# A change to a kernel

A Trainium2 kernel in raw Bass. Each change is traced through the code before it is run; then its result is given, and at the end why.

## The inputs

The reference program's inputs, by name, type and shape:

~~~text
x: float32 [32, 128, 128]
ctx_1024: float32 [32, 77, 128]
g_xattn: float32 [1]
g_ffn: float32 [1]
L0_xattn_w_q: float32 [128, 128]
L0_xattn_w_k: float32 [128, 128]
L0_xattn_w_v: float32 [128, 128]
L0_xattn_w_o: float32 [128, 128]
L0_ffn_sW1: float32 [1, 128, 512]
L0_ffn_sb1: float32 [1, 512]
L0_ffn_sW2: float32 [1, 512, 128]
L0_ffn_sb2: float32 [1, 128]
L0_ffn_rW1: float32 [15, 128, 256]
L0_ffn_rb1: float32 [15, 256]
L0_ffn_rW2: float32 [15, 256, 128]
L0_ffn_rb2: float32 [15, 128]
L0_ffn_gW: float32 [128, 15]
L0_ffn_gb: float32 [15]
~~~

## The kernel

This version passes the check below. Parts that the changes do not touch are left out, as marked.

~~~python
import math
from contextlib import ExitStack
import concourse.bass as bass
from concourse import mybir
P = 128
F32 = mybir.dt.float32
F32R = mybir.dt.float32r
I32 = mybir.dt.int32
U32 = mybir.dt.uint32
ALU = mybir.AluOpType
ACT = mybir.ActivationFunctionType
AX = mybir.AxisListType
EPS = 1e-5
def flamingo_kernel(nc, x, ctxT, g_xattn, g_ffn, wqT, wkT, wvT, woT, w1_chunks, b1_cols, sW2, w2_experts, b2, sb2,
                    gW, gb, ident, picks, consts, out):
    B, S, D = x.shape
    KP = ctxT.shape[1] // B
    KV = KP - 1
    H, DK = 16, 8
# ... lines 20 to 25 left out
    GB = 4
    NG = B // GB
    GT = GB * S
    GK = GB * KP
    EP = gW.shape[1]
    E = EP - 1
    NCH = w1_chunks.shape[1]
    CR, CS = 2, 4
    K = 3
    SCALE = float(DK) ** -0.5
    HALF = NG // 2
    BT = HALF * GT
    BLK = 256
    BC = BLK // P
    NX = NY = 4
    NF = BT * K // BLK
    NT = E + 1
    NB = NF + NT // 2
    NU = 2 * NB
    NW = NT // 2
    SLOTS = NF + NT
    PAIRED = NX - 1
# ... lines 48 to 70 stand in the diff
        return n * (2 * 16 if r == PAIRED else 16)
    def wholes(u):
        return u + 1 - (u + 1) // NX
    with ExitStack() as ctx:
        def sb(name, shape, dt=F32):
            return ctx.enter_context(nc.sbuf_tensor(name, shape, dt))
        def sem(name):
            return ctx.enter_context(nc.semaphore(name))
        x_all = sb("x_all", [P, B, D])
        xn2_all = sb("xn2_all", [P, B, D])
        w2_all = sb("w2_all", [P, E * CR * P])
# ... lines 82 to 87 left out
        w1 = sb("w1", [P, 2, NCH, P], F32R)
# ... lines 89 to 92 left out
        gw_sb = sb("gw_sb", [P, EP])
        gb_bc = sb("gb_bc", [P, E])
        con = sb("con", [P, consts.shape[1]])
        after = con[:, 0:P]
        expert_rows = con[0:EP, P:2 * P]
# ... lines 98 to 111 stand in the diff
        ident_r = sb("ident_r", [P, P], F32R)
        half_pow = sb("half_pow", [P, GB])
# ... lines 114 to 116 left out
        zeros = sb("zeros", [P, 4 * D])
# ... lines 118 to 126 left out
        pair_w1 = sb("pair_w1", [P, 2, CR, P])
# ... lines 128 to 130 left out
        oT = sb("oT", [P, 2, 2 * S])
# ... lines 132 to 134 left out
        x2T = sb("x2T", [P, GT])
# ... lines 136 to 142 left out
        picked = sb("picked", [P, GB, K, E])
        chosen = sb("chosen", [P, 2, GB + 1, EP], F32R)
        seen = sb("seen", [P, 2, EP], F32R)
        placed = sb("placed", [P, GB, K, E])
# ... lines 147 to 161 stand in the diff
        s_hi, s_lo = ([k_flat[:, 2 * m * GT + r * GT:2 * m * GT + (r + 1) * GT] for r in range(2)] for m in range(2))
        picks_raw = xn2_all[KS:KT, 0:10, :].rearrange("p t d -> p (t d)")[:, 0:HQ * GK]
        picks_r = w1_ring[KS:KT].rearrange("p r m c f -> p (r m c f)")[:, 0:HQ * GK]
        w1_now = [w1_ring[:, r] for r in range(PAIRED)]
# ... lines 166 to 168 left out
        x_rows = [raw_flat[:, r * BLK:(r + 1) * BLK].rearrange("p (c d) -> p c d", c=BC) for r in range(NX)]
# ... lines 170 to 172 left out
        y_rows = [y_flat[:, r * BLK:(r + 1) * BLK].rearrange("p (c d) -> p c d", c=BC) for r in range(NY)]
# ... lines 174 to 176 left out
        GBACK = GB * K * D
        back_k = k_flat[:, 4 * GT:4 * GT + 5 * GBACK].bitcast(F32)
        back_q = q_stack[:].bitcast(F32).rearrange("p u g t -> p (u g t)")
        back = [b.rearrange("p (m d) -> p m d", m=GB * K) for b in [v_flat[:, r * GBACK:(r + 1) * GBACK] for r in range(2)]
# ... lines 181 to 183 left out
        psum = ctx.enter_context(nc.psum_tensor("psum", [P, 8, 512], F32))
# ... lines 185 to 203 left out
        rows_in = [sem(f"rows{r}_in") for r in range(NX)]
        w2_in = sem("w2_in")
        pair_w1_in = sem("pair_w1_in")
        rows_out = [sem(f"rows{r}_out") for r in range(NY)]
        back_in = [sem(f"back{j}_in") for j in range(NG - 1)]
        last_in = [sem(f"last{b}_in") for b in range(GB)]
        pads_in = [sem(f"pads{h}_in") for h in range(2)]
        spare_in = sem("spare_in")
# ... lines 212 to 217 left out
        pads_ready = sem("pads_ready")
# ... lines 219 to 254 left out
        t1_done = sem("t1_done")
# ... lines 256 to 278 left out
        counted = sem("counted")
        counts_out = sem("counts_out")
        expanded = sem("expanded")
        back_step = sem("back_step")
        filled_step = sem("filled_step")
# ... lines 284 to 293 stand in the diff
        xs_lo_ready = sem("xs_lo_ready")
        l1_done = sem("l1_done")
# ... lines 296 to 323 left out
        def _(sp):
# ... lines 325 to 369 left out
            def load_w1(p):
# ... lines 371 to 373 left out
                sp.dma_start(w_raw[:, p % 2, 0:ends - p * 4, :], w1_chunks[:, p * 4:ends, :]).then_inc(w_raw_in[p % 2], 16)
            pad_words = {}
            def pad_rows(h, e):
                if e % 2 == 0:
                    pad_words[h, e // 2] = sp.value_load(pad_pair[0:1, h * EP // 2 + e // 2:h * EP // 2 + e // 2 + 1], min_val=0, max_val=(1 << 24) - 1)
# ... lines 379 to 405 stand in the diff
                    sp.wait_ge(q_done, NG)
                    sp.wait_ge(v_done, NG)
                    sp.wait_ge(k_sent, NG * 16)
                part = slice(i * E * CR * P // 3, (i + 1) * E * CR * P // 3)
                sp.dma_start(w2_all[:, part], w2_experts[:, part]).then_inc(w2_in, 16)
# ... lines 411 to 451 left out
            for dst, src in ((gb_bc[:], gb.rearrange("(a e) -> a e", a=1).partition_broadcast(P)),
                             (sb2_bc[:], sb2.partition_broadcast(P)), (gw_sb[:], gW), (con[:], consts), (b1c[:], b1_cols),
                             (w2_shared[:], sW2.rearrange("(c p) d -> p c d", p=P))):
                sp.dma_start(dst, src).then_inc(moe_in, 16)
# ... lines 456 to 464 stand in the diff
                    sp.wait_ge(s_done, t * HG)
                if (t - 2) % 3 == 0 and 2 <= (t - 2) // 3 + 1 < PIECES:
# ... lines 467 to 473 left out
                    load_ctx(g + 3)
                if o == 2 and g + 2 < NG:
# ... lines 476 to 483 stand in the diff
                    sp.wait_ge(pads_ready, 1)
                    for e in range(EP // 2) if t == 27 else range(EP // 2, E):
# ... lines 486 to 513 stand in the diff
                sp.wait_ge(combined, (j + 1) * K)
                sp.dma_start(out[j * GB:(j + 1) * GB, :, :].rearrange("b t d -> t b d"), x_all[:, j * GB:(j + 1) * GB, :]).then_inc(out_done, 16)
            for b in range(GB):
                sp.wait_ge(combined, (NG - 1) * K + (b + 1) * K)
                sp.dma_start(out[B - GB + b, :, :], x_all[:, B - GB + b, :]).then_inc(out_done, 16)
            sp.wait_ge(out_done, (NG - 1 + GB) * 16)
        @block.gpsimd
        def _(pool):
            pool.memset(half_pow[:], -0.5)
            pool.memset(pad_count[:], 0.0)
            pool.memset(zeros[:], 0.0).then_inc(zeroed, 1)
# ... lines 525 to 542 left out
            def scatter(r, first, end):
                half = r // HALF
# ... lines 545 to 592 left out
            def gather(n):
                j, m = divmod(n, GB * K)
                half = j // HALF
                if n == 0:
# ... lines 597 to 610 stand in the diff
            while given < len(later):
# ... lines 612 to 627 left out
        def _(act):
# ... lines 629 to 747 left out
            def lead_rows(u):
                act.wait_ge(turned, u + 1)
                if u >= 2:
                    act.wait_ge(l1_done, (u - 1) * CR)
                nc.scalar.activation(xs_hi[u % 2], psum[:, u % 2, 0:BLK], ACT.Copy).then_inc(xs_hi_ready, 1)
            experts_of = {}
# ... lines 754 to 767 stand in the diff
                for c in range(CR):
                    act.wait_ge(l1_done, u * CR + c + 1)
                    for i, e in enumerate(of):
# ... lines 771 to 788 stand in the diff
            nc.scalar.activation(gelu_probe[:], tanh_g[:], ACT.Gelu)
            for u in range(NU):
                gelu(u)
                if u == 0:
                    onT_leaves(B - 1)
                if 4 <= u < 6:
# ... lines 795 to 809 stand in the diff
                    act.wait_ge(s_l1, (j - 1) * CS)
                nc.scalar.activation(s_hi[j % 2], psum[:, j % 2, :], ACT.Copy).then_inc(s_hi_ready, 1)
            def gelu_shared(j):
                if j >= 2:
                    act.wait_ge(s_l2, j - 1)
                elif j == 0:
                    act.wait_ge(y_ready, NU)
# ... lines 817 to 823 stand in the diff
            lead_shared(0)
# ... lines 825 to 832 left out
        def _(dve):
# ... lines 834 to 911 left out
            def indices(r):
# ... lines 913 to 917 left out
                at = (r - NG + 2) * GB
# ... lines 919 to 931 left out
            def rows(r):
# ... lines 933 to 948 left out
            def gates_of(first, end, exps):
# ... lines 950 to 954 left out
                dve.wait_ge(gate_step, first * 3 + 2)
                nc.vector.scalar_tensor_tensor(gate_of[:, first * GB:end * GB, :], exps[:, :, E:E + K], tanh_g[:, 1:2],
                                               inverse[:, 0:n].unsqueeze(2).broadcast_to([P, n, K]), ALU.mult, ALU.mult).then_inc(gate_step, 1)
            def table(h, step):
                ps = table_ps
                if step == 0:
                    dve.wait_ge(counted, h + 1)
                    nc.vector.tensor_tensor(pad_count[:, 0:E], ps[0:1, 16:16 + E], expert_base[0:1, :], ALU.subtract).then_inc(pads_counted, 1)
                    dve.wait_ge(pads_counted, h + 1)
                    by_pair = pad_count[:].rearrange("a (w k) -> a w k", k=2)
                    nc.vector.scalar_tensor_tensor(pad_pair[:, h * EP // 2:(h + 1) * EP // 2], by_pair[:, :, 1], float(AREA), by_pair[:, :, 0], ALU.mult, ALU.add
                                                   ).then_inc(pads_ready, 1)
                    nc.vector.tensor_copy(counts[:], ps[0:EP, 0:2]).then_inc(counts_out, 1)
                elif step == 1:
# ... lines 969 to 999 stand in the diff
                    dve.wait_ge(l1_done, (u - 1) * CR)
                    nc.vector.tensor_copy(xs_whole, psum[:, u % 2, 0:BLK]).then_inc(xs_lo_ready, 1)
                    return
# ... lines 1003 to 1027 stand in the diff
                    ins = nc.vector.tensor_tensor(y_rows[u % NY][:, i * size:(i + 1) * size, :], got[:, i * size:(i + 1) * size, :],
                                                  b2_all[:, bass.ds(e * D, D)].unsqueeze(1).broadcast_to([P, size, P]), ALU.add)
                ins.then_inc(y_ready, 1)
            heads = v_pad[:].rearrange("p u (s c) -> p u s c", c=VP)
            def ones(u):
                dve.wait_ge(v_zeroed, 2 * u + 1)
                nc.vector.memset(heads[:, u, :, 2 * DK:2 * DK + 1], 1.0)
                nc.vector.memset(heads[:, u, :, VP // 2 + DK + 1:VP // 2 + DK + 2], 1.0).then_inc(v_zeroed, 1)
                dve.wait_ge(v_zeroed, 2 * u + 2)
# ... lines 1037 to 1056 left out
            for t in range(B):
# ... lines 1058 to 1109 left out
                if t == 3:
                    dve.wait_ge(moe_in, MOE_IN)
                    dve.wait_ge(zeroed, 2)
                    nc.vector.tensor_copy(after_r[:], after)
# ... lines 1114 to 1138 stand in the diff
                dve.wait_ge(sb2_scaled, 1)
                group = x_all[:, j * GB:(j + 1) * GB, :]
                nc.vector.tensor_tensor(group, group, sb2_bc[:].unsqueeze(1).broadcast_to([P, GB, D]), ALU.add).then_inc(base_added, 1)
            def combine_last(b):
                j, t = NG - 1, B - GB + b
                dve.wait_ge(last_in[b], K * 16)
# ... lines 1145 to 1147 left out
                for k in range(K):
                    if k >= 1:
                        dve.wait_ge(combined, j * K + b * K + k)
                    nc.vector.scalar_tensor_tensor(x_all[:, t, :], back[j][:, k * GB + b, :], gate_of[:, t, k:k + 1], x_all[:, t, :],
                                                   ALU.mult, ALU.add).then_inc(combined, 1)
# ... lines 1153 to 1172 left out
            for u in range(NU):
# ... lines 1174 to 1199 left out
                if u == 13:
                    place(NG - 1)
                    rows(NG - 1)
                if u == 14:
# ... lines 1204 to 1215 stand in the diff
            def add_shared(j):
                dve.wait_ge(s_l2, j + 1)
# ... lines 1218 to 1220 left out
                nc.vector.tensor_tensor(mixed, psum[:, 4 + j % 2 * 2, :].rearrange("p (b d) -> p b d", b=GB), xn2_all[:, group, :], ALU.add).then_inc(s_mixed, 1)
# ... lines 1222 to 1224 left out
                nc.vector.scalar_tensor_tensor(x_all[:, group, :], mixed, tanh_g[:, 1:2], x_all[:, group, :], ALU.mult, ALU.add).then_inc(s_added, 1)
# ... lines 1226 to 1239 left out
        def _(pe):
# ... lines 1241 to 1359 left out
            def ranks(r):
# ... lines 1361 to 1363 left out
                of = chosen[:, r % 2, 0:GB].rearrange("p b e -> p (b e)")
                ps = rank_ps(r)
# ... lines 1366 to 1371 left out
            def table(h, step):
                ps = table_ps
                if step == 0:
                    pe.wait_ge(route_step, (HALF * (h + 1) - 1) * ROUTE + 8)
                    nc.tensor.matmul(ps[0:2, 16:16 + EP], ones_r[:, 0:2], seen[:, h, :], start=True, stop=True)
                    nc.tensor.matmul(ps[0:EP, 0:2], seen[:, h, :], ones_r[:, 0:2], start=True, stop=True).then_inc(counted, 1)
                elif step == 1:
                    pe.wait_ge(counts_out, h + 1)
# ... lines 1380 to 1403 stand in the diff
            pe.wait_ge(ident_in, 16)
# ... lines 1405 to 1422 left out
            def layer1(u):
# ... lines 1424 to 1426 left out
                else:
                    pe.wait_ge(staged, wholes(u))
                for c in range(CR):
                    if u >= 1:
                        pe.wait_ge(gelu_done, (u - 1) * CR + c + 1)
                    ps = psum[:, 2 + c, 0:BLK]
                    if paired(u):
                        for i in range(2):
                            ins = nc.tensor.matmul(ps[:, i * P:(i + 1) * P], pair_w1[:, i, c, :], xs_whole[:, i * P:(i + 1) * P], start=True, stop=True)
                        ins.then_inc(l1_done, 1)
                        continue
                    nc.tensor.matmul(ps, w1_now[u % NX][:, 0, c, :], xs_hi[u % 2], start=True, stop=False)
                    nc.tensor.matmul(ps, w1_now[u % NX][:, 0, c, :], xs_lo[u % 2], start=False, stop=False)
# ... lines 1440 to 1461 stand in the diff
                g, o = divmod(t, GB)
                ahead = g + 2 < NG
                if t + 1 < B:
# ... lines 1465 to 1546 left out
            def layer1_shared(j):
                pe.wait_ge(s_lo_ready, j + 1)
                for c in range(CS):
# ... lines 1550 to 1553 left out
                    ps = psum[:, (2, 3, 5, 7)[c], :]
# ... lines 1555 to 1579 left out
def kernel(**inputs):
# ... lines 1581 to 1583 left out
    data = {k.replace("L0_xattn_", "").replace("L0_ffn_", ""): np.asarray(v) for k, v in inputs.items()}
# ... lines 1585 to 1590 left out
    experts = data["gW"].shape[1]
# ... lines 1592 to 1597 left out
    rows = np.arange(P)
# ... lines 1599 to 1601 left out
    half = data["x"].shape[0] * data["x"].shape[1] // 2
    size = 256
    per = half // size
    whole, units = half * 3 // size, experts + 1
    real = rows < experts * per
    after = rows[:, None] < rows[None]
    expert_rows = (rows[:, None] == rows[None] // per) & real[None] & (rows[:, None] < experts)
    area = 4096
# ... lines 1610 to 1624 stand in the diff
        a = np.ascontiguousarray(data[name])
        arrays[f"in_{name}"] = a
        args.append(nc.dram_tensor(f"in_{name}", a.shape, mybir.dt.from_np(a.dtype), kind="ExternalInput").ap())
    shape = data["x"].shape
# ... lines 1629 to 1632 left out
~~~

## The check

Each version is built for the chip and then run in the instruction-level simulator with its race detector on. The run must end, and the outputs must be finite and agree with the reference within bounds. A version can fail by a data race, a semaphore race, a deadlock, NaN or inf, wrong values, a read of memory that it has not written, or a refusal by the build. The simulator fills memory that was never written with NaN and refuses most reads of bytes that still belong to an earlier tile.

## Change 1, to the kernel above

~~~diff
--- before.py
+++ after.py
@@ -48,23 +48,20 @@
     assert NF == (NX - 1) * NW and NB % NX == 0
     AREA = 4096
     SPARE = (E - 1) * AREA + BT + 2 * BLK
-    LEAST = BT * K // P
-    UNITS = LEAST + NT
     HALF_ROWS = (E + 1) * AREA
-    OUT_CODES = 128
-    UNIT_CODES = HALF_ROWS // P
-    WHOLE_BOUND = "whole blocks are counted in pairs of units"
-    OUT_BOUND = "results are stored to UNITS and their spares, which OUT_CODES exceeds"
-    assert UNITS + E // 2 * BC + NT <= OUT_CODES
+    EXPERT_BOUND = "a slot holds one of the experts"
+    WORD_BOUND = "codes are at most 8 bits each, three to a word"
+    PAIR_BOUND = "codes of units are at most 9 bits each, two to a word"
     VP = 64
     ROUTE = 8
-    TABLE = 7
+    BACK = 14
+    TABLE = 6
     PIECES = -(-NCH // 4)
     TABLE_AT = HALF * GB + 9
     xd = [nc.dram_tensor(f"rows_by_expert{h}", [HALF_ROWS, D], F32) for h in range(2)]
     qd = nc.dram_tensor("q_split", [2, P, 2, GT], F32)
     kd = nc.dram_tensor("k_split", [2, P, 2, GK], F32)
-    yd = [nc.dram_tensor(f"outs_by_unit{h}", [(OUT_CODES + 1) * P, D], F32) for h in range(2)]
+    yd = [nc.dram_tensor(f"outs_by_block{h}", [NB * BLK, D], F32) for h in range(2)]
     def paired(u):
         return u % NX == PAIRED
     def rounds(r, n):
@@ -98,14 +95,15 @@
         at = 2 * P
         expert_iota = con[:, at:at + E]
         expert_base = con[:, at + E:at + 2 * E]
-        before = con[:, at + 2 * E:at + 3 * E]
-        at += 3 * E
+        at += 2 * E
+        before_rows, through_rows, own_rows, before_units = (con[:, at + i * E:at + (i + 1) * E] for i in range(4))
+        at += 4 * E
         floors = con[:, at:at + 2]
-        pair_vals, unit_vals, expert_vals, one_col = (con[:, at + 2 + i:at + 3 + i] for i in range(4))
-        at += 6
+        pair_vals, unit_vals, expert_vals, odd_unit = ([con[:, at + 2 + i:at + 3 + i] for i in n] for n in (range(3), range(3, 5), range(5, 10), range(10, 11)))
+        at += 13
         slot_iota = con[:, at:at + SLOTS]
         unit_iota = con[:, at + SLOTS:at + SLOTS + NT]
-        spare_outs = con[0:1, at + SLOTS + NT:at + 2 * SLOTS + NT]
+        spare_words = con[0:1, at + SLOTS + NT:at + SLOTS + NT + 3]
         after_r = sb("after_r", [P, P], F32R)
         ones_r = sb("ones_r", [P, P], F32R)
         ident_sb = sb("ident_sb", [P, P])
@@ -147,15 +145,16 @@
         row_of = sb("row_of", [P, NG, GB * K], I32)
         gate_of = sb("gate_of", [P, B, K])
         counts = sb("counts", [EP, 2])
-        filled = sb("filled", [P, 4])
-        slot_of = sb("slot_of", [P, 4])
-        block_at = sb("block_at", [P, SLOTS + NT])
-        block_free = sb("block_free", [1, SLOTS])
-        block_table = sb("block_table", [1, 2 * NW, 3, NX + 1], I32)
+        filled = sb("filled", [P, 3])
+        slot_of = sb("slot_of", [P, 3])
+        block_at = sb("block_at", [P, SLOTS])
+        unit_at = sb("unit_at", [P, NT])
+        block_words = sb("block_words", [1, 2 * NW, 3], I32)
         pad_count = sb("pad_count", [1, EP])
         pad_pair = sb("pad_pair", [1, EP], I32)
-        moved = sb("moved", [P, 2, E])
-        where = x2T[:, 0:GB * HALF // 2 * K * E].rearrange("p (t k e) -> p t k e", k=K, e=E)
+        moved = sb("moved", [P, 2, 3, E])
+        where, past = (m.rearrange("p (t k e) -> p t k e", k=K, e=E) for m in (x2T[:, 0:GB * HALF // 2 * K * E],
+                                                                              oT[:].rearrange("p u t -> p (u t)")[:, 0:GB * HALF // 2 * K * E]))
         move = placed[:].rearrange("p b k e -> p (b k e)")[:, 0:GB * HALF // 2 * K].rearrange("p (t k) -> p t k", k=K)
         back_row = sb("back_row", [P, NG, GB * K], I32)
         k_flat = k_heads[:].rearrange("p u g h b k -> p (u g h b k)")
@@ -284,10 +283,10 @@
         filled_out = sem("filled_out")
         slotted = sem("slotted")
         slot_out = sem("slot_out")
+        unit_found = sem("unit_found")
         at_ready = sem("at_ready")
         table_done = sem("table_done")
         table_ready = sem("table_ready")
-        code_step = sem("code_step")
         staged = sem("staged")
         turned = sem("turned")
         xs_hi_ready = sem("xs_hi_ready")
@@ -379,27 +378,35 @@
                 word = pad_words[h, e // 2]
                 count = word % AREA if e % 2 == 0 else word // AREA
                 sp.dma_start(xd[h][bass.ds(count + e * AREA, P), :], zeros[:, 0:D]).then_inc(pads_in[h], 16)
-            codes = {}
+            words, unit_pairs, experts = {}, {}, {}
             def load_rows(u):
                 half, v = divmod(u, NB)
                 if v == 0:
                     sp.wait_ge(table_ready, TABLE * (half + 1))
                     sp.wait_ge(scattered[half], HALF * GB * K * 16)
                     sp.wait_ge(pads_in[half], E * 16)
-                    sp.wait_ge(spare_in, 4 * 16)
+                    sp.wait_ge(spare_in, 2 * 16)
                 if u == 0:
                     sp.wait_ge(w1_ready, PIECES)
                 if v % NX == 0:
-                    _, codes[u // NX] = nc.values_load_multi_w_load_instructions(block_table[0:1, u // NX, 0:2, :], engines=[mybir.EngineType.SP],
-                                                                                 min_val=0, max_val=UNIT_CODES - 1)
+                    _, (words[u // NX], pairs, experts[u // NX]) = nc.values_load_multi_w_load_instructions(
+                        block_words[0:1, u // NX, :], engines=[mybir.EngineType.SP], min_val=0, max_val=(1 << 24) - 1, skip_runtime_bounds_check_because=WORD_BOUND)
+                    unit_pairs[u // NX] = nc.s_assert_within(pairs, 0, (1 << 18) - 1, skip_runtime_bounds_check_because=PAIR_BOUND)
                 if u >= NX:
                     sp.wait_ge(turned, u - NX + 1)
                 if not paired(u):
-                    code = nc.s_assert_within(codes[u // NX][v % NX], 0, UNIT_CODES // 2 - 1, skip_runtime_bounds_check_because=WHOLE_BOUND)
+                    word = words[u // NX]
+                    code = word % 256 if v % NX == 0 else word // (1 << 8) % 256 if v % NX == 1 else word // (1 << 16)
                     sp.dma_start(x_rows[u % NX], xd[half][bass.ds(code * BLK, BLK), :].rearrange("(p c) d -> p c d", c=BC)).then_inc(rows_in[u % NX], 16)
                     return
+                for code, i in ((unit_pairs[u // NX] % 512, 0), (unit_pairs[u // NX] // 512, 1)):
+                    sp.dma_start(x_rows[PAIRED][:, i, :], xd[half][bass.ds(code * P, P), :]).then_inc(rows_in[PAIRED], 16)
+            def load_pair_w1(q):
+                if q >= 1:
+                    sp.wait_ge(l1_done, q * NX * CR)
                 for i in range(2):
-                    sp.dma_start(x_rows[PAIRED][:, i, :], xd[half][bass.ds(codes[u // NX][PAIRED + i] * P, P), :]).then_inc(rows_in[PAIRED], 16)
+                    e = nc.s_assert_within(experts[q] // (1 << 4 * (PAIRED + i)) % 16, 0, E - 1, skip_runtime_bounds_check_because=EXPERT_BOUND)
+                    sp.dma_start(pair_w1[:, i], w1_chunks[:, bass.ds(e * CR + CS, CR), :]).then_inc(pair_w1_in, 16)
             def load_w2(i):
                 if i == 0:
                     sp.wait_ge(xT_done, NG)
@@ -456,9 +463,6 @@
             for h in range(2):
                 sp.dma_start(xd[h][SPARE:SPARE + BLK, :].rearrange("(p c) d -> p (c d)", c=BC), zeros[:, 0:BC * D]
                              ).then_inc(spare_in, 16)
-            def clear_outs(h):
-                sp.dma_start(yd[h][LEAST * P:UNITS * P, :].rearrange("(p c) d -> p c d", p=P), zeros[:, 0:D].unsqueeze(1).broadcast_to([P, NT, D])
-                             ).then_inc(spare_in, 16)
             for t in range(B):
                 g, o = divmod(t, GB)
                 if t >= 1:
@@ -476,8 +480,6 @@
                     send_q(g + 2)
                 if o == 3 and g + 2 < NG:
                     send_k(g + 2)
-                if t == 8 or t == 12:
-                    clear_outs(t // 4 - 2)
                 if 25 <= t < 28:
                     load_w2(t - 25)
                 if t == 27 or t == 29:
@@ -486,28 +488,27 @@
                         pad_rows(0, e)
             for u in range(NX):
                 load_rows(u)
+            load_pair_w1(0)
             sp.wait_ge(av_done, B - 1)
             sp.dma_start(b2_all, b2.partition_broadcast(P)).then_inc(b2_in, 16)
-            def out_at(u, i=0):
-                return nc.s_assert_within(codes[u // NX][NX + 1 + u % NX + i], 0, OUT_CODES - 1, skip_runtime_bounds_check_because=OUT_BOUND) * P
             def store_rows(u):
-                half = u // NB
+                half, v = divmod(u, NB)
                 sp.wait_ge(y_ready, u + 1)
-                if not paired(u):
-                    sp.dma_start(yd[half][bass.ds(out_at(u), BLK), :].rearrange("(p c) d -> p c d", c=BC), y_rows[u % NY]).then_inc(rows_out[u % NY], 16)
-                    return
-                for i in range(2):
-                    sp.dma_start(yd[half][bass.ds(out_at(u, i), P), :], y_rows[PAIRED][:, i, :]).then_inc(rows_out[PAIRED], 16)
+                at = (NF + v // NX if paired(u) else v - v // NX) * BLK
+                dst = yd[half][at:at + BLK, :].rearrange("(c p) d -> p c d" if paired(u) else "(p c) d -> p c d", c=BC)
+                sp.dma_start(dst, y_rows[u % NY]).then_inc(rows_out[u % NY], 16)
             for u in range(NX, NU):
                 if u == NX:
                     load_rows(u)
                     load_rows(u + 1)
                 if u + 2 < NU:
                     load_rows(u + 2)
+                if u % NX == 2:
+                    load_pair_w1(u // NX)
                 store_rows(u - NY)
-                if 20 <= u < 30:
+                if 17 <= u < 17 + E:
                     sp.wait_ge(pads_ready, 2)
-                    pad_rows(1, u - 20)
+                    pad_rows(1, u - 17)
             for u in range(NU - NY, NU):
                 store_rows(u)
             for j in range(NG - 1):
@@ -597,14 +598,14 @@
                     pool.wait_ge(st_done, B * HG)
                     pool.wait_ge(av_done, B)
                 if n % (HALF * GB * K) == 0:
-                    pool.wait_ge(back_step, half * 8 + 8)
+                    pool.wait_ge(back_step, (half + 1) * BACK)
                     for q in range(NY):
-                        pool.wait_ge(rows_out[q], rounds(q, NW * (half + 1)))
+                        pool.wait_ge(rows_out[q], 16 * NW * (half + 1))
                 if j < NG - 1:
                     k, b = divmod(m, GB)
                 else:
                     b, k = divmod(m, K)
-                nc.gpsimd.indirect_dma_start(back[j][:, k * GB + b, :], None, yd[half][0:UNITS * P, :],
+                nc.gpsimd.indirect_dma_start(back[j][:, k * GB + b, :], None, yd[half][:, :],
                                              bass.IndirectOffsetOnAxis(ap=back_row[:, j, b * K + k:b * K + k + 1], axis=0)).then_inc(back_in[j] if j < NG - 1 else last_in[b], 16)
             later = [(NG - 3, m) for m in range(1, GB * K)] + [(r, m) for r in (NG - 2, NG - 1) for m in range(GB * K)]
             given = u = 0
@@ -754,14 +755,13 @@
             def read_experts(q):
                 if q % NW == 0:
                     act.wait_ge(table_ready, TABLE * (q // NW + 1))
-                _, experts_of[q] = nc.values_load_multi_w_load_instructions(block_table[0:1, q, 2, :], engines=[mybir.EngineType.Activation],
-                                                                            min_val=0, max_val=E - 1)
-            def load_pair_w1(q):
-                for i in range(2):
-                    act.dma_start(pair_w1[:, i], w1_chunks[:, bass.ds(experts_of[q][PAIRED + i] * CR + CS, CR), :]).then_inc(pair_w1_in, 16)
+                _, (experts_of[q],) = nc.values_load_multi_w_load_instructions(block_words[0:1, q, 2:3], engines=[mybir.EngineType.Activation],
+                                                                               min_val=0, max_val=(1 << 20) - 1, skip_runtime_bounds_check_because=EXPERT_BOUND)
+            def expert(u, i=0):
+                return nc.s_assert_within(experts_of[u // NX] // (1 << 4 * (u % NX + i)) % 16, 0, E - 1, skip_runtime_bounds_check_because=EXPERT_BOUND)
             def gelu(u):
                 half, v = divmod(u, NB)
-                of = experts_of[u // NX][v % NX:v % NX + 2 if paired(u) else v % NX + 1]
+                of = [expert(u, i) for i in range(2 if paired(u) else 1)]
                 size = BLK // len(of)
                 if u >= 2:
                     act.wait_ge(l2_done, u - 1)
@@ -771,18 +771,10 @@
                         ins = nc.scalar.activation(hid[u % 2][:, c, i * size:(i + 1) * size], psum[:, 2 + c, i * size:(i + 1) * size], ACT.Gelu,
                                                    bias=b1c[:, bass.ds(e * CR + (CS + c), 1)])
                     ins.then_inc(gelu_done, 1)
-            pad_words = {}
-            def pad_rows(h, e):
-                if e % 2 == 0:
-                    pad_words[h, e // 2] = act.value_load(pad_pair[0:1, h * EP // 2 + e // 2:h * EP // 2 + e // 2 + 1], min_val=0, max_val=(1 << 24) - 1)
-                word = pad_words[h, e // 2]
-                count = word % AREA if e % 2 == 0 else word // AREA
-                act.dma_start(xd[h][bass.ds(count + e * AREA, P), :], zeros[:, 0:D]).then_inc(pads_in[h], 16)
             x2T_leaves(NG - 2)
             lead_rows(0)
             lead_rows(1)
             read_experts(0)
-            load_pair_w1(0)
             onT_leaves(B - 2)
             oT_leaves(B - 1)
             act.wait_ge(tanh_done, 1)
@@ -795,15 +787,10 @@
                     apply2(NG - 1, (u - 4) * 2, (u - 3) * 2)
                 if u == 7:
                     x2T_leaves(NG - 1)
-                if u == 18:
-                    act.wait_ge(pads_ready, 2)
-                if u in (18, 20, 22, 24, 26):
-                    pad_rows(1, 10 + (u - 18) // 2)
                 if u + 2 < NU and not paired(u + 2):
                     lead_rows(u + 2)
-                if paired(u) and u + 1 < NU:
+                if u % NX == 1 and u + NX < NU:
                     read_experts(u // NX + 1)
-                    load_pair_w1(u // NX + 1)
             def lead_shared(j):
                 act.wait_ge(s_turned, j + 1)
                 if j >= 2:
@@ -817,7 +804,7 @@
                 else:
                     act.wait_ge(l2_done, NU)
                     for r in range(NY):
-                        act.wait_ge(rows_out[r], rounds(r, 2 * NW))
+                        act.wait_ge(rows_out[r], 16 * 2 * NW)
                 for c in range(CS):
                     act.wait_ge(s_l1, j * CS + c + 1)
                     nc.scalar.activation(hid_s[j % 2][:, c, :], psum[:, (2, 3, 5, 7)[c], :], ACT.Gelu, bias=b1c[:, c:c + 1]).then_inc(s_gelu, 1)
@@ -969,31 +956,24 @@
                     dve.wait_ge(expanded, h + 1)
                     nc.vector.tensor_tensor(filled[:, 0:2], ps[:, 2:4], floors, ALU.is_gt).then_inc(filled_step, 1)
                     dve.wait_ge(filled_step, h + 1)
-                    nc.vector.tensor_tensor(filled[:, 2:3], filled[:, 1:2], filled[:, 0:1], ALU.subtract)
-                    nc.vector.tensor_tensor(filled[:, 3:4], filled[:, 1:2], filled[:, 0:1], ALU.add).then_inc(filled_out, 1)
+                    nc.vector.tensor_tensor(filled[:, 2:3], filled[:, 1:2], filled[:, 0:1], ALU.subtract).then_inc(filled_out, 1)
                 elif step == 2:
                     dve.wait_ge(slotted, h + 1)
-                    nc.vector.scalar_tensor_tensor(moved[:, h, :], ps[:, 16:16 + E], float(P), expert_base, ALU.mult, ALU.subtract).then_inc(table_ready, 1)
-                    nc.vector.tensor_copy(slot_of[:], ps[:, 4:8]).then_inc(slot_out, 1)
+                    nc.vector.tensor_copy(slot_of[:], ps[:, 4:7]).then_inc(slot_out, 1)
+                    to_whole, past_whole, first_past = (moved[:, h, i, :] for i in range(3))
+                    nc.vector.tensor_tensor(to_whole, ps[:, 64:64 + E], expert_base, ALU.subtract).then_inc(table_ready, 1)
+                    nc.vector.tensor_scalar(past_whole, ps[:, 80:80 + E], float(NF * BLK + (NT - 1) * P), None, ALU.add).then_inc(table_ready, 1)
+                    nc.vector.tensor_tensor(first_past, ps[:, 96:96 + E], expert_base, ALU.add).then_inc(table_ready, 1)
                     dve.wait_ge(slot_out, h + 1)
-                    nc.vector.tensor_scalar(block_at[:, 0:SLOTS], slot_iota, slot_of[:, 0:1], filled[:, 0:1], ALU.is_equal, ALU.mult)
-                    nc.vector.tensor_scalar(block_at[:, SLOTS:SLOTS + NT], unit_iota, slot_of[:, 2:3], filled[:, 2:3], ALU.is_equal, ALU.mult).then_inc(at_ready, 1)
+                    nc.vector.tensor_scalar(unit_at[:], unit_iota, slot_of[:, 2:3], filled[:, 2:3], ALU.is_equal, ALU.mult).then_inc(unit_found, 1)
+                    nc.vector.tensor_scalar(block_at[:], slot_iota, slot_of[:, 0:1], filled[:, 0:1], ALU.is_equal, ALU.mult).then_inc(unit_found, 1)
+                    dve.wait_ge(unit_found, 2 * h + 2)
+                    nc.vector.tensor_tensor(unit_at[:], unit_at[:], block_at[:, NF:SLOTS], ALU.add).then_inc(at_ready, 1)
                 else:
                     dve.wait_ge(table_done, h + 1)
-                    code, expert, unit = (ps[0:1, i * SLOTS:(i + 1) * SLOTS] for i in range(3))
-                    def of_wholes(line):
-                        return line[:, 0:NF].rearrange("a (w k) -> a w k", k=PAIRED)
-                    def of_units(line):
-                        return line[:, NF:SLOTS].rearrange("a (w k) -> a w k", k=2)
-                    rows_at, outs_at, expert_at = (block_table[:, h * NW:(h + 1) * NW, i] for i in range(3))
-                    nc.vector.scalar_tensor_tensor(block_free[:], code, 0.0, spare_outs, ALU.is_equal, ALU.mult).then_inc(code_step, 1)
-                    nc.vector.tensor_scalar(rows_at[:, :, 0:PAIRED], of_wholes(code), float(SPARE // BLK), None, ALU.add).then_inc(table_ready, 1)
-                    nc.vector.tensor_scalar(rows_at[:, :, PAIRED:NX + 1], of_units(code), float(SPARE // P), None, ALU.add).then_inc(table_ready, 1)
-                    nc.vector.tensor_scalar(expert_at[:, :, 0:PAIRED], of_wholes(expert), float(E - 1), None, ALU.add).then_inc(table_ready, 1)
-                    nc.vector.tensor_scalar(expert_at[:, :, PAIRED:NX + 1], of_units(expert), float(E - 1), None, ALU.add).then_inc(table_ready, 1)
-                    dve.wait_ge(code_step, h + 1)
-                    nc.vector.tensor_tensor(outs_at[:, :, 0:PAIRED], of_wholes(unit), of_wholes(block_free[:]), ALU.add).then_inc(table_ready, 1)
-                    nc.vector.tensor_tensor(outs_at[:, :, PAIRED:NX + 1], of_units(unit), of_units(block_free[:]), ALU.add).then_inc(table_ready, 1)
+                    for i in range(3):
+                        nc.vector.tensor_scalar(block_words[:, h * NW:(h + 1) * NW, i], ps[0:1, i * NW:(i + 1) * NW], spare_words[:, i:i + 1], None, ALU.add
+                                                ).then_inc(table_ready, 1)
             def trail_rows(u):
                 if paired(u):
                     dve.wait_ge(turned, u + 1)
@@ -1003,25 +983,27 @@
                 dve.wait_ge(xs_hi_ready, wholes(u))
                 nc.vector.tensor_tensor(xs_lo[u % 2], psum[:, u % 2, 0:BLK], xs_hi[u % 2].bitcast(F32), ALU.subtract).then_inc(xs_lo_ready, 1)
             experts_of = {}
+            def expert(u, i=0):
+                return nc.s_assert_within(experts_of[u // NX] // (1 << 4 * (u % NX + i)) % 16, 0, E - 1, skip_runtime_bounds_check_because=EXPERT_BOUND)
             def stage(u):
-                q, at = divmod(u, NX)
+                q = u // NX
                 if u % NB == 0:
                     dve.wait_ge(table_ready, TABLE * (u // NB + 1))
-                if at == 0:
-                    _, experts_of[q] = nc.values_load_multi_w_load_instructions(block_table[0:1, q, 2, :], engines=[mybir.EngineType.DVE],
-                                                                                min_val=0, max_val=E - 1)
+                if u % NX == 0:
+                    _, (experts_of[q],) = nc.values_load_multi_w_load_instructions(block_words[0:1, q, 2:3], engines=[mybir.EngineType.DVE],
+                                                                                   min_val=0, max_val=(1 << 20) - 1, skip_runtime_bounds_check_because=EXPERT_BOUND)
                 if paired(u):
                     return
                 if u >= NX:
                     dve.wait_ge(l1_done, (u - NX + 1) * CR)
-                nc.vector.tensor_copy(w1_now[u % NX], w1[:, :, bass.ds(experts_of[q][at] * CR + CS, CR), :]).then_inc(staged, 1)
+                nc.vector.tensor_copy(w1_now[u % NX], w1[:, :, bass.ds(expert(u) * CR + CS, CR), :]).then_inc(staged, 1)
             def rows_result(u):
                 dve.wait_ge(l2_done, u + 1)
                 if u >= NY:
-                    dve.wait_ge(rows_out[u % NY], rounds(u % NY, u // NY))
+                    dve.wait_ge(rows_out[u % NY], 16 * (u // NY))
                 if u == 0:
                     dve.wait_ge(b2_in, 16)
-                of = experts_of[u // NX][u % NX:u % NX + 2 if paired(u) else u % NX + 1]
+                of = [expert(u, i) for i in range(2 if paired(u) else 1)]
                 size = BC // len(of)
                 got = psum[:, 4 + u % 2 * 2, 0:BLK].rearrange("p (c d) -> p c d", c=BC)
                 for i, e in enumerate(of):
@@ -1114,25 +1096,33 @@
                     start_base()
                     nc.vector.tensor_scalar(sb2_bc[:], sb2_bc[:], tanh_g[:, 1:2], None, ALU.mult).then_inc(sb2_scaled, 1)
             def back_rows(step):
-                half, part = divmod(step, 8)
-                quarter, part = divmod(part, 4)
+                half, part = divmod(step, BACK)
+                quarter, part = divmod(part, BACK // 2)
                 groups = slice(half * HALF + quarter * HALF // 2, half * HALF + (quarter + 1) * HALF // 2)
                 shape = [P, GB * HALF // 2, K, E]
+                to_whole, past_whole, first_past = (moved[:, half, i, :].unsqueeze(1).unsqueeze(1).broadcast_to(shape) for i in range(3))
+                row = row_of[:, groups, :].rearrange("p j (b k) -> p (j b) k", b=GB)
                 dve.wait_ge(table_ready, TABLE * (half + 1))
                 if step == 0:
                     dve.wait_ge(rows_placed, NG)
+                    dve.wait_ge(t1_done, B)
                 if step > 0:
                     dve.wait_ge(back_step, step)
                 if part == 0:
-                    ins = nc.vector.tensor_tensor(where[:], expert_iota.unsqueeze(1).unsqueeze(1).broadcast_to(shape),
+                    ins = nc.vector.tensor_tensor(past, row.unsqueeze(3).broadcast_to(shape), first_past, ALU.is_ge)
+                elif part == 1:
+                    ins = nc.vector.tensor_tensor(past, past, past_whole, ALU.mult)
+                elif part == 2:
+                    ins = nc.vector.tensor_tensor(past, past, to_whole, ALU.add)
+                elif part == 3:
+                    ins = nc.vector.tensor_tensor(where, expert_iota.unsqueeze(1).unsqueeze(1).broadcast_to(shape),
                                                   top_at[:, groups, :, 0:K].rearrange("p j b k -> p (j b) k").unsqueeze(3).broadcast_to(shape), ALU.is_equal)
-                elif part == 1:
-                    ins = nc.vector.tensor_tensor(where[:], where[:], moved[:, half, :].unsqueeze(1).unsqueeze(1).broadcast_to(shape), ALU.mult)
-                elif part == 2:
-                    ins = nc.vector.tensor_reduce(move, where[:], AX.X, ALU.add)
+                elif part == 4:
+                    ins = nc.vector.tensor_tensor(where, where, past, ALU.mult)
+                elif part == 5:
+                    ins = nc.vector.tensor_reduce(move, where, AX.X, ALU.add)
                 else:
-                    ins = nc.vector.tensor_tensor(back_row[:, groups, :].rearrange("p j (b k) -> p (j b) k", b=GB),
-                                                  row_of[:, groups, :].rearrange("p j (b k) -> p (j b) k", b=GB), move, ALU.add)
+                    ins = nc.vector.tensor_tensor(back_row[:, groups, :].rearrange("p j (b k) -> p (j b) k", b=GB), row, move, ALU.add)
                 ins.then_inc(back_step, 1)
             def add_base(j):
                 dve.wait_ge(xn2_ready, (j + 1) * GB)
@@ -1204,12 +1194,12 @@
                     weigh(NG - 1)
                 if 15 <= u < 19:
                     table(1, u - 15)
-                if 21 <= u < 29:
-                    back_rows(u - 21)
+                if 17 <= u < 17 + BACK:
+                    back_rows(u - 17)
                 if NB + 2 <= u < NB + 2 + NG:
                     add_base(u - NB - 2)
-                if NB + 10 <= u < NB + 18:
-                    back_rows(u - NB - 2)
+                if NB + 10 <= u < NB + 10 + BACK:
+                    back_rows(u - NB - 10 + BACK)
             def trail_shared(j):
                 dve.wait_ge(s_hi_ready, j + 1)
                 nc.vector.tensor_tensor(s_lo[j % 2], psum[:, j % 2, :], s_hi[j % 2].bitcast(F32), ALU.subtract).then_inc(s_lo_ready, 1)
@@ -1380,24 +1370,25 @@
                     nc.tensor.matmul(ps[:, 2:4], expert_rows, counts[:], start=True, stop=True).then_inc(expanded, 1)
                 elif step == 2:
                     pe.wait_ge(filled_out, h + 1)
-                    nc.tensor.matmul(ps[:, 16:16 + E], filled[:, 3:4].broadcast_to([P, P]), before, start=True, stop=True)
-                    nc.tensor.matmul(ps[:, 4:8], after, filled[:], start=True, stop=True).then_inc(slotted, 1)
+                    nc.tensor.matmul(ps[:, 4:7], after, filled[:], start=True, stop=True)
+                    whole, unit = (filled[:, i:i + 1].broadcast_to([P, P]) for i in (0, 2))
+                    nc.tensor.matmul(ps[:, 64:64 + E], whole, before_rows, start=True, stop=True)
+                    nc.tensor.matmul(ps[:, 80:80 + E], whole, through_rows, start=True, stop=False)
+                    nc.tensor.matmul(ps[:, 80:80 + E], unit, before_units, start=False, stop=True)
+                    nc.tensor.matmul(ps[:, 96:96 + E], whole, own_rows, start=True, stop=True).then_inc(slotted, 1)
                 else:
                     pe.wait_ge(at_ready, h + 1)
-                    wholes_at, split_at, units_at = block_at[:, 0:NF], block_at[:, NF:SLOTS], block_at[:, SLOTS:SLOTS + NT]
-                    code, expert, unit = (ps[0:1, i * SLOTS:(i + 1) * SLOTS] for i in range(3))
-                    unit_of = slot_of[:, 3:4]
-                    nc.tensor.matmul(code[:, 0:NF], pair_vals, wholes_at, start=True, stop=True)
-                    nc.tensor.matmul(expert[:, 0:NF], expert_vals, wholes_at, start=True, stop=True)
-                    nc.tensor.matmul(unit[:, 0:NF], unit_of, wholes_at, start=True, stop=True)
-                    nc.tensor.matmul(code[:, NF:SLOTS], unit_vals, units_at, start=True, stop=False, skip_group_check=True)
-                    nc.tensor.matmul(code[:, NF:SLOTS], unit_vals, split_at, start=False, stop=False, skip_group_check=True)
-                    nc.tensor.matmul(code[:, NF:SLOTS:2], one_col, split_at[:, 0:NT:2], start=False, stop=True, skip_group_check=True)
-                    nc.tensor.matmul(unit[:, NF:SLOTS], unit_of, units_at, start=True, stop=False, skip_group_check=True)
-                    nc.tensor.matmul(unit[:, NF:SLOTS], unit_of, split_at, start=False, stop=False, skip_group_check=True)
-                    nc.tensor.matmul(unit[:, NF:SLOTS:2], one_col, split_at[:, 0:NT:2], start=False, stop=True, skip_group_check=True)
-                    nc.tensor.matmul(expert[:, NF:SLOTS], expert_vals, units_at, start=True, stop=False, skip_group_check=True)
-                    nc.tensor.matmul(expert[:, NF:SLOTS], expert_vals, split_at, start=False, stop=True, skip_group_check=True).then_inc(table_done, 1)
+                    wholes, pairs, experts = (ps[0:1, i * NW:(i + 1) * NW] for i in range(3))
+                    for k in range(PAIRED):
+                        nc.tensor.matmul(wholes, pair_vals[k], block_at[:, k:NF:PAIRED], start=k == 0, stop=k == PAIRED - 1, skip_group_check=True)
+                    for k in range(2):
+                        nc.tensor.matmul(pairs, unit_vals[k], unit_at[:, k:NT:2], start=k == 0, stop=False, skip_group_check=True)
+                    nc.tensor.matmul(pairs, odd_unit[0], block_at[:, NF + 1:SLOTS:2], start=False, stop=True, skip_group_check=True)
+                    for k in range(PAIRED):
+                        nc.tensor.matmul(experts, expert_vals[k], block_at[:, k:NF:PAIRED], start=k == 0, stop=False, skip_group_check=True)
+                    for k in range(2):
+                        ins = nc.tensor.matmul(experts, expert_vals[PAIRED + k], unit_at[:, k:NT:2], start=False, stop=k == 1, skip_group_check=True)
+                    ins.then_inc(table_done, 1)
             pe.wait_ge(k_weight_in, 16)
             front_k(0)
             front_k(1)
@@ -1440,22 +1431,24 @@
                     nc.tensor.matmul(ps, w1_now[u % NX][:, 1, c, :], xs_hi[u % 2], start=False, stop=True).then_inc(l1_done, 1)
             experts_of = {}
             def read_expert(u):
-                q, at = divmod(u, NX)
                 if u % NB == 0:
                     pe.wait_ge(table_ready, TABLE * (u // NB + 1))
-                if at == 0:
-                    _, experts_of[q] = nc.values_load_multi_w_load_instructions(block_table[0:1, q, 2, :], engines=[mybir.EngineType.PE],
-                                                                                min_val=0, max_val=E - 1)
+                if u % NX == 0:
+                    _, (experts_of[u // NX],) = nc.values_load_multi_w_load_instructions(block_words[0:1, u // NX, 2:3], engines=[mybir.EngineType.PE],
+                                                                                         min_val=0, max_val=(1 << 20) - 1, skip_runtime_bounds_check_because=EXPERT_BOUND)
+            def expert(u, i):
+                return nc.s_assert_within(experts_of[u // NX] // (1 << 4 * (u % NX + i)) % 16, 0, E - 1, skip_runtime_bounds_check_because=EXPERT_BOUND)
             def layer2(u):
                 if u == 0:
                     pe.wait_ge(w2_in, 3 * 16)
                 pe.wait_ge(gelu_done, (u + 1) * CR)
                 if u >= 2:
                     pe.wait_ge(y_ready, u - 1)
+                of = [expert(u, i) for i in range(2 if paired(u) else 1)]
                 for b in range(BC):
                     for c in range(CR):
                         ins = nc.tensor.matmul(psum[:, 4 + u % 2 * 2, b * P:(b + 1) * P], hid[u % 2][:, c, b * P:(b + 1) * P],
-                                               w2_all[:, bass.ds(experts_of[u // NX][u % NX + (b if paired(u) else 0)] * (CR * P) + c * P, P)], start=c == 0, stop=c == CR - 1)
+                                               w2_all[:, bass.ds(of[b % len(of)] * (CR * P) + c * P, P)], start=c == 0, stop=c == CR - 1)
                 ins.then_inc(l2_done, 1)
             turn_max(0)
             for t in range(B):
@@ -1610,15 +1603,16 @@
     first = rows // per * area + rows % per * size
     floors = np.where(real[:, None], first[:, None] + np.array([[P, 0]]), 1 << 24)
     spare = (experts - 1) * area + half + 2 * size
-    vals = np.stack([(first - spare) // size, (first - spare) // P, rows // per - (experts - 1), np.ones(P)], axis=1)
     iota = np.arange(experts)
-    slots = np.concatenate([np.arange(whole), whole + (units - 1 - np.arange(units)) // 2, np.arange(units)])
-    least, first_free = whole - experts // 2, half * 3 // P + units
-    spares = np.concatenate([first_free + 2 * np.maximum(np.arange(whole) - least, 0), first_free + 2 * (whole - least) + np.arange(units)])
+    vals = np.stack([(first - spare) // size * (1 << 8 * k) for k in range(3)] + [(first - spare) // P * (1 << 9 * k) for k in range(2)]
+                    + [(rows // per - (experts - 1)) * (1 << 4 * k) for k in range(5)] + [np.full(P, 1 << 9)], axis=1)
+    places = np.arange(units)
+    slots = np.concatenate([np.arange(whole), whole + places // 2, units - 1 - places,
+                            [sum(spare // size << 8 * k for k in range(3)), sum(spare // P << 9 * k for k in range(2)), sum((experts - 1) << 4 * k for k in range(5))]])
     lines = np.broadcast_to(np.concatenate([iota, iota * area]), (P, 2 * experts))
-    before = rows[:, None] // per < iota[None]
-    data["consts"] = np.concatenate([after, expert_rows, lines, before, floors, vals, np.broadcast_to(np.concatenate([slots, spares]), (P, len(slots) + len(spares)))],
-                                    axis=1).astype(np.float32)
+    of = rows[:, None] // per
+    counted = [size * (of < iota[None]), -size * (of <= iota[None]), size * (of == iota[None]), -P * (of < iota[None])]
+    data["consts"] = np.concatenate([after, expert_rows, lines] + counted + [floors, vals, np.broadcast_to(slots, (P, len(slots)))], axis=1).astype(np.float32)
     nc = bacc.Bacc("TRN2", target_bir_lowering=False, num_devices=1)
     arrays, args = {}, []
     for name in _INS:
~~~

### Trace

**Step 1. Hunks in order.**
- Constants: `TABLE` goes 7 to 6, `BACK = 14`, and `yd` shrinks to `NB * BLK` rows.
- Constant slices: `before_rows`, `through_rows`, `own_rows`, `before_units`, more value columns, `spare_words`.
- SBUF: `filled` and `slot_of` have 3 columns. `unit_at` and `block_words` are new, `moved` is wider, and `past` lies over `oT`.
- Semaphores: `unit_found` is added and `code_step` removed.
- SP: `load_rows` decodes packed words, `load_pair_w1` moves here from ACT, and `clear_outs` goes.
- SP: `store_rows` uses static addresses. The pads of half 1 run at `17 <= u < 17 + E`.
- Pool: `gather` waits on `BACK` and on 16 per round.
- ACT: experts come from one word. Its pads and w1 loads are removed.
- DVE: table steps 2 and 3, `stage`, `rows_result`, a 14-step `back_rows`, new u ranges.
- PE: table matmuls in PSUM columns 4:7, 64, 80 and 96, then 0:24. Host constants follow.

**Step 2. Sizes.** The old code pads experts `u - 20` for u = 20..29 on SP, that is 0..9. ACT pads `10 + (u - 18) // 2` for five values of u, that is 10..14. SP waits for `E * 16`, so E = 15, EP = 16 and NT = 16. Then NW = 8. The assertion `NF == (NX - 1) * NW` gives NF = 24, so NB = 32, NU = 64 and SLOTS = 40.

**Step 3. Do packed words stay exact?** SPARE = 14·4096 + 2048 + 512 = 59904, which gives 234 in blocks of 256 and 468 in units of 128. Three whole codes are at most 234·65793, about 15.4 million and under 2^24. Two unit codes are at most 468·513 = 240084, under 2^18. Five experts are 14·69905, under 2^20. The magnitudes fit fp32, and each word fits within its `min_val`/`max_val`.

**Step 4. Do splits and units collide?** Take 24+s wholes (f full, w partly full above 128 rows) and u units. The row total gives 256s + u ≤ 127w, so 2s < w whenever s > 0, and w + u ≤ 15. Splits take places 0 to 2s-1 and units take 15, 14, and so on downwards. They stay apart within 16 places. The second half of a split block gets +1 through `odd_unit[0]` (512) on the odd places, as its code sits at bit 9.

**Step 5. Do stored rows and gathered rows agree?** `store_rows` puts v = 4q+k at 256·(3q+k) and a pair at 6144 + 256q, unit c at +128c. In `back_rows` a whole row becomes row − base + 256W. A split block s lands at 256s, which equals 6144 + 256(s−24), so one formula covers both. A unit row adds 6144 + 1920 − 256(W+O) − 128U once `row >= first_past`, which is place 15−U. The addresses agree.

**Step 6. PSUM groups in the table.** `ps[:, 80:80 + E]` is started by `through_rows` and added to by `before_units` directly after. The later start at column 96 clears bits of the bank but not data, and nothing adds to 80 again. In step 3 each of the three groups finishes before the next starts. The old code already reached column 120 on partition 0, so width 111 lies inside columns it addressed. Ordering against DVE: `at_ready` comes after the reads of 4:7, 64, 80 and 96 in DVE's strict FIFO, and the `unit_found` wait precedes the add. This closes.

**Step 7. `table_ready` count.** Step 2 gives three increments and step 3 gives three, matching `TABLE = 6`. For `back_step`, half 0 runs at u = 17..30 as steps 0..13 and half 1 at u = 42..55 as steps 14..27. The pool waits for 14 and 28. Parts 0..6 cover the seven branches.

**Step 8. `past` over `oT`.** It needs 8·3·15 = 360 of 512 columns. Step 0 adds `dve.wait_ge(t1_done, B)`. What increments `t1_done` is left out, so this point stays open.

**Step 9. Can `load_pair_w1` block SP for ever?** At loop u = 4q+2 it waits `l1_done >= 16q`, units through u−3. For u = 10 this is unit 7. Stores 0..5 are already issued and rows through 12 are loaded. Layer 1 of unit 7 needs results of at most unit 6, which need store 2. No cycle shows here. The calls at u = 6..62 plus the first make 16 loads, one for each q.

**Step 10. Pads of half 1 against rows of half 1.** Are all 15 pads issued before SP waits for them? The loop body in order is `if u + 2 < NU: load_rows(u + 2)`, then `load_pair_w1`, then `store_rows(u - NY)`, then `if 17 <= u < 17 + E: ... pad_rows(1, u - 17)`.
- u = 17: `load_rows(19)`, store 13, pad 0.
- u = 29: `load_rows(31)`, store 25, pad 12. So far 13 pads are issued, and `pads_in[1]` can reach 13·16 = 208.
- u = 30: `load_rows(32)` comes first. `divmod(32, 32)` gives half 1, v = 0, so SP meets `sp.wait_ge(pads_in[half], E * 16)`, which is 240.

Pads 13 and 14 belong to u = 30 and u = 31, both later in the same SP stream.

**Step 11. Does another engine supply the missing 32?** The ACT `pad_rows` and its calls at u = 18..26 are deleted. The remaining printed calls outside the loop are `pad_rows(0, e)` at t = 27 and 29, which raise `pads_in[0]`. In the old version SP finished its ten pads at u = 29 and ACT gave five, so 240 was reachable. Now `pads_in[1]` stops at 208. SP cannot pass its own wait, so unit 32 is never loaded and turned, and PE, ACT and DVE stall behind it. No timing of the other engines changes this.

**Step 12. Other places.** The `spare_in` wait drops from 4·16 to 2·16 and matches the two remaining spare stores. `rows_out` is 16 per round in all four slots, and its waits are 16·NW·(half+1), 16·(u // NY) and 16·2·NW. These agree.

**Step 13. Forecast.** The arithmetic, packing and addresses hold. The open point on `t1_done` is only a possibility. The wait in step 10 is certain on every schedule: SP waits for 240 on `pads_in[1]` while the last two pads sit behind that wait. The run should stop in a deadlock about halfway through the expert units.

Verdict before the run: it deadlocks (chance of passing: 3 in 100).

### Result

The version deadlocked.

~~~text
DeadlockException: Deadlock detected!
simulate(): machine quiescent with 6 timeline(s) still parked — deadlock:
  Core 0: SP waits for an instruction of its own.
  Core 0: SP is stuck at I-1457 (EventSemaphore, just before kernel.py:392): pads1_in (Sem144) is 208 and must be >= 240. SP I-1513 (DMACopy, kernel.py:380) would add 16, but comes 10 instructions after this wait, on the same engine; 1 more instruction would add to it.
  Core 0: PE is stuck at I-12575 (EventSemaphore, just before kernel.py:1412): rows0_in (Sem122) is 128 and must be >= 144. SP I-1474 (DMACopy, kernel.py:400) would add 16, but comes 3 instructions after I-1457, where SP is stuck; 7 more instructions would add to it.
  Core 0: PL is stuck at I-2810 (EventSemaphore, just after kernel.py:549): xs_lo_ready (Sem234) is 32 and must be >= 34. DVE I-7905 (TensorTensor, kernel.py:984) would add 1, but DVE is stuck at it; 31 more instructions would add to it.
  Core 0: ACT is stuck at I-4833 (EventSemaphore, just before kernel.py:753): turned (Sem232) is 32 and must be >= 33. PE I-12577 (Matmult, kernel.py:1412) would add 1, but comes 2 instructions after I-12575, where PE is stuck; 31 more instructions would add to it.
  Core 0: DVE is stuck at I-7905 (TensorTensor, kernel.py:984): xs_hi_ready (Sem233) is 24 and must be >= 25. ACT I-4834 (Activation, kernel.py:753) would add 1, but comes 1 instruction after I-4833, where ACT is stuck; 23 more instructions would add to it.
~~~

## Trying a fix

Steps 10 and 11 found this fault. SP's message gives pads1_in at 208 against 240: 13 pads of 16, with I-1513, one of the two missing, behind I-1457 on SP itself. A repair must put all E pads of half 1 before load_rows(32), which SP reaches at u = 30.

~~~diff
--- before.py
+++ after.py
@@ -507,7 +507,8 @@
                     load_pair_w1(u // NX)
                 store_rows(u - NY)
-                if 17 <= u < 17 + E:
+                if 17 <= u < 17 + EP // 2:
                     sp.wait_ge(pads_ready, 2)
-                    pad_rows(1, u - 17)
+                    for e in range(2 * (u - 17), min(2 * (u - 17) + 2, E)):
+                        pad_rows(1, e)
             for u in range(NU - NY, NU):
                 store_rows(u)
~~~

Two pads a pass cover experts 0 to 14 at u = 17 to 24, so 15 increments of 16 make 240 before the wait at u = 30. The start stays at 17, where the failing run already passed pads_ready, and each packed word is read and used within one pass. The risk is a fault in half 1 that the deadlock hid, such as its second-half table or the 14 steps of back_rows; steps 5 to 7 found those consistent. Chance of passing: 85 in 100.

The patched version passed the check.

The pass confirms that the wait at u = 30 can now be met and that no second fault showed behind it in the simulator; the patched version was not run on a chip. The patch cures the fault: the wait still asks for all 15 pads. It gives up the spacing of one pad a trip, for pairs in u = 17 to 23 and one pad at u = 24, and keeps the rest of the change.

## Why change 1 failed

The deciding rule comes from the code: one instruction stream cannot pass a wait that its own later instructions have to satisfy. Before the change, SP's ten pads ended at u = 29, one trip ahead of the wait, and ACT's stream gave the other five. A chip would hang too (not run); the Trainium skill's "Debugging Trainium Hangs" lists unsatisfiable semaphore waits as a cause.

The trace in hindsight. The forecast was right. Step 10 decided it, by placing `load_rows(32)` at u = 30 ahead of the last two pads, and step 11 closed the other supplier. Step 11 names PE, ACT and DVE as stalled; the message adds Pool. Step 8 rested on left-out lines about `t1_done`; the patched version has the same `past` over `oT`, so its pass settles that doubt for the simulator only. The patched version likewise keeps the packing, addresses and `load_pair_w1` order of steps 3 to 9, unchanged.

To carry over. When a stream waits for a total to which it adds itself, count the increments that it issues before that wait, using the order inside the loop body at the trip where the wait falls, and add only what other streams can supply without passing that wait. Moving work from another engine's stream into the waiting one, as here, changes both counts.
